# A change to a kernel

A Trainium2 kernel in Tile for eight cores. Each change is traced through the code before it is run; then its result is given, and at the end why.

## The inputs

From the reference program:

~~~python
kernel_name = 'mk_seq_preln_d2_jaxref_r8_7814f9'
~~~

The reference program's inputs, by name, type and shape, before any split over the cores:

~~~text
L0_attn_x: bfloat16 [8, 512, 128]
L0_attn_w: bfloat16 [384, 128]
L0_attn_w_out: bfloat16 [128, 128]
L0_ffn_router_w: bfloat16 [8, 128]
L0_ffn_w1: bfloat16 [8, 128, 512]
L0_ffn_b1: bfloat16 [8, 512]
L0_ffn_w2: bfloat16 [8, 512, 128]
L0_ffn_b2: bfloat16 [8, 128]
L1_attn_w_attn: bfloat16 [128, 144]
L1_attn_w_proj: bfloat16 [128, 128]
L1_ffn_w_freq_real: bfloat16 [128, 128]
L1_ffn_w_freq_imag: bfloat16 [128, 128]
L1_ffn_bias: bfloat16 [128]
~~~

## The kernel

This version passes the check below.

~~~python
import numpy as np
import ml_dtypes
import concourse.bass as bass
from concourse import mybir
F32 = mybir.dt.float32
BF = mybir.dt.bfloat16
ALU = mybir.AluOpType
ACT = mybir.ActivationFunctionType
AX = mybir.AxisListType
SCALE = float(1.0 / np.sqrt(8.0))
CAP = 129
ROUNDS = 3
def input_shard_spec():
    return {"L0_attn_x": (("core_a", "core_b", "hbm"), None, None)}
def _consts():
    n = 128
    i = np.arange(n)
    ident = np.eye(n)
    tri = (i[:, None] <= i[None, :]).astype(np.float64)
    ones = np.ones((n, n))
    blk = (i[:, None] // 8 == i[None, :] // 8).astype(np.float64)
    blk16 = (i[:, None] // 16 == i[None, :] // 16).astype(np.float64)
    ang = 2 * np.pi * ((i[:, None] * i[None, :]) % n) / n
    c, s = np.cos(ang), np.sin(ang)
    tri64 = np.zeros((n, n))
    tri64[:, :64] = (i[:, None] % 64 <= np.arange(64)[None, :])
    cen = np.eye(n) - 1.0 / n
    return np.concatenate([ident, tri, ones, blk, blk16, c, s, -s, tri64, cen], axis=1).astype(ml_dtypes.bfloat16)
def _fconsts():
    p = np.arange(128)
    hm = ((p[:, None] // 8) % 4 == np.arange(4)[None, :]).astype(np.float32)
    kk = ((p % 16) + 1).astype(np.float32)[:, None]
    iota9 = np.broadcast_to(np.arange(-1, 8, dtype=np.float32)[None, :], (128, 9))
    m16 = (np.arange(32)[None, :] // 16 == (p[:, None] % 32) // 16).astype(np.float32)
    selc = ((p[:, None] // 16 == np.arange(8)[None, :]) & (p[:, None] % 16 == 0)).astype(np.float32)
    mh = np.full((128, 4), -0.5, np.float32)
    return np.concatenate([hm, kk, selc, mh, np.eye(128, dtype=np.float32), np.ones((128, 128), np.float32), iota9, m16], axis=1).astype(np.float32)
def kernel(tc, ins, outs):
    nc = tc.nc
    out = outs[0]
    V, S, P, G = nc.vector, nc.scalar, nc.tensor, nc.gpsimd
    cdram = nc.inline_tensor(_consts(), name="cbf")
    fdram = nc.inline_tensor(_fconsts(), name="cf32")
    S.preload_act_table_set("natural_log_exp_and_others")
    with tc.sbuf_pool(name="c", bufs=1) as cp, tc.sbuf_pool(name="w", bufs=2) as wp, \
            tc.psum_pool(name="ps", bufs=1) as pp:
        xb = cp.tile([128, 4, 128], BF, name="xb")
        xv = ins["L0_attn_x"][:, :, :].rearrange("b (c p) d -> p (b c) d", p=128)
        nc.sync.dma_start(out=xb[:, 0:2, :], in_=xv[:, 0:2, :])
        nc.scalar.dma_start(out=xb[:, 2:4, :], in_=xv[:, 2:4, :])
        cs = cp.tile([128, 10 * 128], BF, name="cs")
        nc.sync.dma_start(out=cs[:], in_=cdram[:, :])
        w0 = cp.tile([128, 3, 128], BF, name="w0")
        nc.scalar.dma_start(out=w0[:], in_=ins["L0_attn_w"][:, :].rearrange("(k p) d -> p k d", p=128))
        cf = cp.tile([128, 314], F32, name="cf")
        nc.sync.dma_start(out=cf[:], in_=fdram[:, :])
        wout = cp.tile([128, 128], BF, name="wout")
        nc.sync.dma_start(out=wout[:], in_=ins["L0_attn_w_out"][:, :])
        rw = cp.tile([8, 128], BF, name="rw")
        nc.sync.dma_start(out=rw[:], in_=ins["L0_ffn_router_w"][:, :])
        W1r = [cp.tile([128, 4, 512], BF, name=f"w1r{g}") for g in range(2)]
        W1b = [cp.tile([128, 4, 512], BF, name=f"w1b{g}") for g in range(2)]
        W1 = [cp.tile([128, 4, 512], BF, name=f"w1_{g}") for g in range(2)]
        W2 = [cp.tile([128, 4, 4, 128], BF, name=f"w2_{g}") for g in range(2)]
        w1d = ins["L0_ffn_w1"]
        wat = cp.tile([128, 144], BF, name="wat")
        nc.sync.dma_start(out=wat[:], in_=ins["L1_attn_w_attn"][:, :])
        wpr = cp.tile([128, 128], BF, name="wpr")
        nc.sync.dma_start(out=wpr[:], in_=ins["L1_attn_w_proj"][:, :])
        wfr = cp.tile([128, 2, 128], BF, name="wfr")
        nc.sync.dma_start(out=wfr[:, 0, :], in_=ins["L1_ffn_w_freq_real"][:, :])
        nc.sync.dma_start(out=wfr[:, 1, :], in_=ins["L1_ffn_w_freq_imag"][:, :])
        fb = cp.tile([128, 128], BF, name="fb")
        nc.sync.dma_start(out=fb[:], in_=ins["L1_ffn_bias"].rearrange("(o d) -> o d", o=1).to_broadcast([128, 128]))
        for g in range(2):
            es = slice(4 * g, 4 * g + 4)
            nc.sync.dma_start(out=W1r[g][:], in_=w1d[es, :, :].rearrange("e d h -> d e h"))
            nc.sync.dma_start(out=W1b[g][:], in_=w1d[es, 127, :][None, :, :].to_broadcast([128, 4, 512]))
            nc.sync.dma_start(out=W1[g][127:128, :, :], in_=ins["L0_ffn_b1"][es, :][None, :, :])
        for g in range(2):
            es = slice(4 * g, 4 * g + 4)
            nc.sync.dma_start(out=W2[g][:], in_=ins["L0_ffn_w2"][es, :, :].rearrange("e (p k) d -> p e k d", k=4))
        b2 = cp.tile([8, 128], BF, name="b2")
        nc.sync.dma_start(out=b2[:], in_=ins["L0_ffn_b2"][:, :])
        ident, tri, ones, blk, blk16, Cc, Sc, Sn, tri64, cen = (cs[:, 128 * i:128 * i + 128] for i in range(10))
        tri64 = tri64[:, 0:64]
        hm = cf[:, 0:4]
        kk = cf[:, 4:5]
        selc = cf[:, 5:13]
        mh = cf[:, 13:17]
        idf = cf[:, 17:145]
        onesf = cf[:, 145:273]
        iota9 = cf[:, 273:282]
        m16 = cf[:, 282:314]
        def mm(shape=(128, 512), dt=F32):
            return pp.tile(list(shape), dt, name="mm", tag="ch", bufs=3)
        def wt(shape=(128, 512)):
            return pp.tile(list(shape), F32, name="wt", tag="w", bufs=1)
        def unit(shape=(128, 2, 4, 128)):
            return pp.tile(list(shape), F32, name="u", tag="u", bufs=2)
        def sm(shape, dt=F32, name="t", bufs=4):
            return wp.tile(list(shape), dt, name=name, tag=name, bufs=bufs)
        xn1 = cp.tile([128, 4, 128], BF, name="xn1")
        xn2 = cp.tile([128, 4, 128], BF, name="xn2")
        G.memset(xn2[:, :, 127:128], 1.0)
        xnT = cp.tile([128, 4, 128], BF, name="xnT")
        kTx = cp.tile([128, 4, 128], BF, name="kTx")
        kTm = [cp.tile([128, 4, 128], BF, name=f"kTm{i}") for i in range(4)]
        Kt = cp.tile([128, 4, 128], BF, name="Kt")
        Vt = cp.tile([128, 4, 128], BF, name="Vt")
        qsT = cp.tile([128, 4, 128], BF, name="qsT")
        x1 = cp.tile([128, 4, 128], F32, name="x1")
        x2 = cp.tile([128, 4, 128], F32, name="x2")
        xn2T = cp.tile([128, 4, 128], BF, name="xn2T")
        sc = cp.tile([128, 4, 8], F32, name="sc")
        Va = cp.tile([128, 4, 9], BF, name="Va")
        G.memset(Va[:], 1.0)
        def stats(srcs):
            k = len(srcs)
            mv = sm([128, k, 2], name=f"mv{k}")
            for i, s in enumerate(srcs):
                st = sm([128, 6], name="st")
                V.bn_stats(out=st[:], in_=s)
                V.bn_aggr(out=mv[:, i, :], in_=st[:])
            return mv
        def ln(srcs, dsts, n=128, mv=None):
            k = len(srcs)
            mv = mv or stats(srcs)
            ve = sm([128, k], name=f"ve{k}")
            V.tensor_scalar(out=ve[:, :, None], in0=mv[:, :, 1:2], scalar1=1e-5, scalar2=None, op0=ALU.add)
            rs = sm([128, k], name=f"rs{k}")
            G.tensor_tensor(out=rs[:], in0=ve[:], in1=mh[:, 0:k], op=ALU.pow)
            for i, (s, d) in enumerate(zip(srcs, dsts or [])):
                V.tensor_scalar(out=d[:, 0:n], in0=s[:, 0:n], scalar1=mv[:, i, 0:1], scalar2=rs[:, i:i + 1], op0=ALU.subtract, op1=ALU.mult)
            return mv, ve, rs
        def transp(srcs, dst, eng):
            t = mm((128, 4, 128), BF)
            for i, s in enumerate(srcs):
                P.transpose(t[:, i, :], s, ident)
            (S.copy if eng is S else V.tensor_copy)(out=dst, in_=t[:, 0:len(srcs), :])
        wT = cp.tile([128, 3, 128], BF, name="wT")
        transp([w0[:, k, :] for k in range(3)], wT[:], S)
        rq = cp.tile([128, 4, 16], F32, name="rq")
        HF = [dict(hf=h, c2=slice(2 * h, 2 * h + 2), cc=[2 * h, 2 * h + 1]) for h in range(2)]
        def p1_ln(H):
            ln([xb[:, c, :] for c in H["cc"]], [xn1[:, c, :] for c in H["cc"]])
        def p1_proj(H):
            c2 = H["c2"]
            transp([xn1[:, c, :] for c in H["cc"]], xnT[:, c2, :], S)
            m = mm()
            P.matmul(m[:, 0:256], lhsT=wT[:, 1, :], rhs=xnT[:, c2, :].rearrange("p a b -> p (a b)"), start=True, stop=True)
            u = H["u"] = unit((128, 2, 512))
            for i, c in enumerate(H["cc"]):
                P.matmul(u[:, i, 0:384], lhsT=xnT[:, c, :], rhs=wT[:].rearrange("p a b -> p (a b)"), start=True, stop=True)
            S.activation(out=kTx[:, c2, :].rearrange("p a b -> p (a b)"), in_=m[:, 0:256], func=ACT.Exp, scale=SCALE)
        def p1_soft(H):
            c2, u = H["c2"], H["u"]
            ke = sm([128, 2, 128], BF, name="ke", bufs=2)
            S.activation(out=ke[:], in_=u[:, :, 128:256], func=ACT.Exp, scale=SCALE)
            q3 = u[:, :, 0:128].rearrange("p c (h l) -> p c h l", l=8)
            qm = sm([128, 2, 16], name="qm", bufs=2)
            V.tensor_reduce(out=qm[:], in_=q3, axis=AX.X, op=ALU.max)
            qe = H["qe"] = sm([128, 2, 16, 8], name="qe", bufs=2)
            V.tensor_tensor(out=qe[:], in0=q3, in1=qm[:, :, :, None].to_broadcast([128, 2, 16, 8]), op=ALU.subtract)
            V.tensor_scalar(out=Kt[:, c2, :], in0=ke[:], scalar1=1e-6, scalar2=None, op0=ALU.add)
            S.activation(out=qe[:], in_=qe[:], func=ACT.Exp, scale=SCALE)
            S.copy(out=Vt[:, c2, :], in_=u[:, :, 256:384])
        def p1_norm(H):
            c2, qe = H["c2"], H["qe"]
            kn = mm()
            for i, c in enumerate(H["cc"]):
                for c3 in range(c + 1):
                    P.matmul(kn[:, i * 128:(i + 1) * 128], lhsT=(tri if c3 == c else ones), rhs=Kt[:, c3, :], start=(c3 == 0), stop=(c3 == c))
            lk = H["lk"] = sm([128, 256], name="lk", bufs=2)
            S.activation(out=lk[:], in_=kn[:, 0:256], func=ACT.Ln)
            S.activation(out=lk[:], in_=lk[:], func=ACT.Exp, scale=-1.0)
            for i in range(4):
                V.tensor_scalar(out=kTm[i][:, c2, :], in0=kTx[:, c2, :], scalar1=1e-6, scalar2=hm[:, i:i + 1], op0=ALU.add, op1=ALU.mult)
            qs = sm([128, 2, 128], BF, name="qs", bufs=2)
            V.tensor_tensor(out=qs[:].rearrange("p a b -> p (a b)"), in0=qe[:].rearrange("p c h l -> p (c h l)"), in1=lk[:], op=ALU.mult)
            transp([qs[:, i, :] for i in range(2)], qsT[:, c2, :], S)
            qsum = sm([128, 2, 16], name="qsum", bufs=2)
            V.tensor_reduce(out=qsum[:], in_=qe[:], axis=AX.X, op=ALU.add)
            V.reciprocal(out=rq[:, c2, :], in_=qsum[:])
        for st in (p1_ln, p1_proj, p1_soft, p1_norm):
            for H in HF:
                st(H)
        lk = HF[1]["lk"]
        dum = cp.tile([1, 2], F32, name="dum")
        rwd = cp.tile([8, 128], F32, name="rwd")
        rwh = cp.tile([8, 2, 128], BF, name="rwh")
        rw127 = cp.tile([8, 1], F32, name="rw127")
        G.tensor_copy(out=rw127[:], in_=rw[:, 127:128])
        G.tensor_scalar(out=rwd[:], in0=rw[:], scalar1=rw127[:, 0:1], scalar2=None, op0=ALU.subtract)
        G.tensor_copy(out=rwh[:, 0, :], in_=rwd[:])
        G.tensor_tensor(out=rwh[:, 1, :], in0=rwd[:], in1=rwh[:, 0, :], op=ALU.subtract)
        t = mm((128, 4, 128), BF)
        rwT = cp.tile([128, 2, 8], BF, name="rwT")
        for i in range(2):
            P.transpose(t[:, i, 0:8], rwh[:, i, :], ident[0:8, 0:8])
        V.tensor_copy(out=rwT[:], in_=t[:, 0:2, 0:8])
        for e in range(8):
            G.tensor_tensor(out=W1[e // 4][0:127, e % 4, :], in0=W1r[e // 4][0:127, e % 4, :], in1=W1b[e // 4][0:127, e % 4, :], op=ALU.subtract)
        def l0_units(H):
            H["A"] = []
            for c in H["cc"]:
                A = wp.tile([128, 4, 4, 128], BF, name="A", tag="A", bufs=5)
                H["A"].append(A)
                for g in range(2):
                    u = unit()
                    for i in range(4):
                        for jj in range(2):
                            j = 2 * g + jj
                            P.matmul(u[:, jj, i, :], lhsT=kTm[i][32 * j:32 * j + 32, c, :], rhs=qsT[32 * j:32 * j + 32, c, :], start=True, stop=True)
                    uf = u[:].rearrange("p j i t -> p (j i) t")
                    af = A[:, 2 * g:2 * g + 2, :, :].rearrange("p j i t -> p (j i) t")
                    tm = tri[:, None, :].to_broadcast([128, 8, 128])
                    if g == 0 and c == H["cc"][0]:
                        V.tensor_tensor(out=af, in0=uf, in1=tm, op=ALU.mult)
                    else:
                        S.copy(out=af, in_=uf)
                        if H["hf"] == 0:
                            V.tensor_tensor(out=af, in0=af, in1=tm, op=ALU.mult)
                        else:
                            G.affine_select(out=af, in_=af, pattern=[[0, 8], [1, 128]], compare_op=ALU.is_ge, fill=0.0, base=0, channel_multiplier=-1)
        def l0_out(H):
            hf, c2 = H["hf"], H["c2"]
            st = wt((128, 4, 128))
            n0 = 0 if hf else 1
            for k in range(n0, 2):
                c = 2 * hf + k
                for c3 in range(c):
                    P.matmul(st[:, k, :], lhsT=Kt[:, c3, :], rhs=Vt[:, c3, :], start=(c3 == 0), stop=(c3 == c - 1))
            Sb = sm([128, 2, 128], BF, name="Sb", bufs=2)
            V.tensor_tensor(out=Sb[:, n0:, :], in0=st[:, n0:2, :], in1=blk[:, None, :].to_broadcast([128, 2 - n0, 128]), op=ALU.mult)
            y = wt((128, 2, 128))
            first = True
            for ci in range(2):
                c = 2 * hf + ci
                if ci >= n0:
                    P.matmul(y[:, ci, :], lhsT=qsT[:, c, :], rhs=Sb[:, ci, :], start=first, stop=False, skip_group_check=True)
                    first = False
                for h in range(16):
                    P.matmul(y[:, ci, 8 * h:8 * h + 8], lhsT=H["A"][ci][:, h // 4, h % 4, :], rhs=Vt[:, c, 8 * h:8 * h + 8], start=first, stop=(h == 15), skip_group_check=True)
                    first = False
            yb = sm([128, 2, 128], BF, name="yb2", bufs=2)
            V.tensor_tensor(out=yb[:].rearrange("p c (h l) -> p c h l", l=8), in0=y[:].rearrange("p c (h l) -> p c h l", l=8), in1=rq[:, c2, :, None].to_broadcast([128, 2, 16, 8]), op=ALU.mult)
            yT = sm([128, 2, 128], BF, name="yT2", bufs=2)
            transp([yb[:, 0, :], yb[:, 1, :]], yT[:], V if hf else S)
            m = mm((128, 2, 128))
            for ci in range(2):
                P.matmul(m[:, ci, :], lhsT=ident, rhs=xb[:, 2 * hf + ci, :], start=(ci == 0), stop=False, skip_group_check=True)
            for ci in range(2):
                P.matmul(m[:, ci, :], lhsT=yT[:, ci, :], rhs=wout[:], start=False, stop=True, skip_group_check=True)
            H["mv"] = stats([m[:, ci, :] for ci in range(2)])
            S.copy(out=x1[:, c2, :], in_=m[:])
        scr = cp.tile([128, 4, 8, 16], F32, name="scr")
        def router(H):
            hf, c2, cc_ = H['hf'], H['c2'], H['cc']
            ln([x1[:, c, :] for c in cc_], [xn2[:, c, :] for c in cc_], n=127, mv=H['mv'])
            transp([xn2[:, c, :] for c in cc_], xn2T[:, c2, :], V if hf else S)
            m = mm()
            for i, c in enumerate(cc_):
                for k in range(2):
                    P.matmul(m[:, 8 * i:8 * i + 8], lhsT=xn2T[:, c, :], rhs=rwT[:, k, :], start=(k == 0), stop=(k == 1))
            lg = m[:, 0:16].rearrange("p (c e) -> p c e", e=8)
            rm = sm([128, 2], name="rm")
            V.tensor_reduce(out=rm[:], in_=lg, axis=AX.X, op=ALU.max)
            z = sm([128, 2, 8], name="z")
            V.tensor_tensor(out=z[:], in0=lg, in1=rm[:, :, None].to_broadcast([128, 2, 8]), op=ALU.subtract)
            S.activation(out=z[:], in_=z[:], func=ACT.Tanh, scale=0.5)
            dn = sm([128, 2, 8], name="dn")
            V.tensor_scalar(out=dn[:], in0=z[:], scalar1=-1.0, scalar2=1.0, op0=ALU.mult, op1=ALU.add)
            V.reciprocal(out=dn[:], in_=dn[:])
            V.scalar_tensor_tensor(out=z[:], in0=z[:], scalar=1.0, in1=dn[:], op0=ALU.add, op1=ALU.mult)
            V.tensor_reduce(out=rm[:], in_=z[:], axis=AX.X, op=ALU.add)
            V.reciprocal(out=rm[:], in_=rm[:])
            V.tensor_tensor(out=sc[:, c2, :], in0=z[:], in1=rm[:, :, None].to_broadcast([128, 2, 8]), op=ALU.mult)
            V.tensor_copy(out=scr[:, c2, :, :], in_=sc[:, c2, :, None].to_broadcast([128, 2, 8, 16]))
            for c in cc_:
                P.transpose(pT[:, c * 128:(c + 1) * 128], scr[:, c, :, :].rearrange("p e k -> p (e k)"), idf)
            V.tensor_copy(out=pr[:, hf * 256:hf * 256 + 256], in_=pT[:, hf * 256:hf * 256 + 256])
        wkm = cp.tile([128, 4, 4, 4, 8], BF, name="wkm")
        G.memset(wkm[:], 0.0)
        for i in range(4):
            G.tensor_copy(out=wkm[:, i, :, i, :], in_=wat[:, None, 128:136].to_broadcast([128, 4, 8]))
        AT = cp.tile([128, 128], BF, name="AT")
        BT = cp.tile([128, 128], BF, name="BT")
        Mf = cp.tile([128, 128], BF, name="Mf")
        m = mm()
        P.matmul(m[:, 0:128], lhsT=wfr[:, 0, :], rhs=Cc, start=True, stop=False)
        P.matmul(m[:, 0:128], lhsT=wfr[:, 1, :], rhs=Sc, start=False, stop=True)
        S.mul(AT[:], m[:, 0:128], 1.0 / 128)
        m = mm()
        P.matmul(m[:, 0:128], lhsT=wfr[:, 1, :], rhs=Cc, start=True, stop=False)
        P.matmul(m[:, 0:128], lhsT=wfr[:, 0, :], rhs=Sn, start=False, stop=True)
        S.mul(BT[:], m[:, 0:128], 1.0 / 128)
        m = mm()
        P.matmul(m[:, 0:128], lhsT=AT[:], rhs=Cc, start=True, stop=False)
        P.matmul(m[:, 0:128], lhsT=BT[:], rhs=Sn, start=False, stop=True)
        S.copy(out=Mf[:], in_=m[:, 0:128])
        Mc = cp.tile([128, 128], BF, name="Mc")
        m = mm()
        P.matmul(m[:, 0:128], lhsT=cen, rhs=Mf[:], start=True, stop=True)
        S.copy(out=Mc[:], in_=m[:, 0:128])
        wpT = cp.tile([128, 1, 128], BF, name="wpT")
        transp([wpr[:]], wpT[:], S)
        WP = cp.tile([128, 2, 128], BF, name="WP")
        G.tensor_copy(out=WP[:, 0, :], in_=wpr[:])
        m = mm()
        P.matmul(m[:, 0:128], lhsT=wpT[:, 0, :], rhs=Mc[:], start=True, stop=True)
        S.copy(out=WP[:, 1, :], in_=m[:, 0:128])
        l0_units(HF[0])
        l0_out(HF[0])
        l0_units(HF[1])
        S.activation(out=dum[:, 0:1], in_=HF[1]['A'][1][0:1, 2, 0, 0:1], func=ACT.Gelu)
        l0_out(HF[1])
        pr = cp.tile([128, 512], F32, name="pr")
        pT = wt()
        router(HF[0])
        router(HF[1])
        hT = [[cp.tile([128, 4, 256], BF, name=f"hT{e}_{hf}") for hf in range(2)] for e in range(8)]
        def gelu(hf, fill=None, last=None):
            xr = xn2T[:, 2 * hf:2 * hf + 2, :].rearrange("p a b -> p (a b)")
            for e in range(8):
                u = unit((128, 4, 256))
                w1e = W1[e // 4][:, e % 4, :].rearrange("d (p k) -> d k p", k=4)
                for k in range(4):
                    P.matmul(u[:, k, :], lhsT=w1e[:, k, :], rhs=xr, start=True, stop=True)
                S.activation(out=hT[e][hf][:], in_=u[:], func=ACT.Gelu)
                if last and e == 7:
                    last()
                for f in (fill or [])[:6]:
                    f()
                if fill:
                    del fill[:6]
        tk = pT
        gelu(0)
        CH = [None] * 4
        def moe_mm(c, gs=(0, 1), lazy=False):
            if c != 2:
                us = [(mm if c == 0 or (c, g) == (1, 0) else wt)((128, 4, 128))[:] if g in gs else None for g in range(2)]
            else:
                u = unit((128, 8, 128))
                us = [u[:, 0:4, :], u[:, 4:8, :]]
            def one(g, e, k):
                P.matmul(us[g][:, e, :], lhsT=hT[4 * g + e][c // 2][:, k, (c % 2) * 128:(c % 2) * 128 + 128], rhs=W2[g][:, e, k, :], start=(k == 0), stop=(k == 3))
            todo = [(g, e, k) for g in gs for e in range(4) for k in range(4)]
            if lazy:
                return us, [lambda a=a: one(*a) for a in todo]
            for a in todo:
                one(*a)
            return us
        junk = cp.tile([128, 512], F32, name="junk")
        junk2 = cp.tile([128, 512], F32, name="junk2")
        w = 1.0 / 17.0
        lo = None
        th = sm([128, 1], name="th")
        V.tensor_scalar(out=th[:], in0=kk, scalar1=w, scalar2=None, op0=ALU.mult)
        for r in range(ROUNDS):
            w2 = w / 17.0
            cnt = sm([128, 1], name="cnt")
            V.tensor_scalar(out=junk[:], in0=pr[:], scalar1=th[:, 0:1], scalar2=None, op0=ALU.is_ge, op1=ALU.add, accum_out=cnt[:])
            cT = sm([128, 32], name="cT")
            V.transpose(out=cT[:], in_=cnt[:, 0:1].to_broadcast([128, 32]))
            cM = sm([128, 32], name="cM")
            n = sm([128, 1], name="n")[:]
            V.scalar_tensor_tensor(out=cM[:], in0=cT[:], scalar=CAP - 0.5, in1=m16, op0=ALU.is_ge, op1=ALU.mult, accum_out=n)
            base = sm([128, 1], name="base")
            last = r == ROUNDS - 1
            if lo is None:
                V.tensor_scalar(out=base[:], in0=kk, scalar1=w2, scalar2=None, op0=ALU.mult)
            elif last:
                V.tensor_scalar(out=base[:], in0=lo[:], scalar1=w, scalar2=None, op0=ALU.add)
            else:
                V.tensor_scalar(out=base[:], in0=kk, scalar1=w2, scalar2=lo[:, 0:1], op0=ALU.mult, op1=ALU.add)
            th = sm([128, 1], name="th")
            V.scalar_tensor_tensor(out=th[:], in0=n, scalar=w, in1=base[:], op0=ALU.mult, op1=ALU.add)
            lo2 = sm([128, 1], name="lo")
            if lo is None:
                V.tensor_scalar(out=lo2[:], in0=n, scalar1=w, scalar2=None, op0=ALU.mult)
            elif not last:
                V.scalar_tensor_tensor(out=lo2[:], in0=n, scalar=w, in1=lo[:], op0=ALU.mult, op1=ALU.add)
            lo = lo2
            w = w2
        hi = th
        cnh = sm([128, 1], name="cnt")
        V.scalar_tensor_tensor(out=junk[:], in0=pr[:], scalar=hi[:, 0:1], in1=pr[:], op0=ALU.is_lt, op1=ALU.mult)
        V.tensor_scalar(out=junk2[:], in0=pr[:], scalar1=hi[:, 0:1], scalar2=None, op0=ALU.is_ge, op1=ALU.add, accum_out=cnh[:])
        m8 = sm([128, 8], name="m8")
        V.max(out=m8[:], in_=junk[:])
        oh9 = sm([128, 9], name="oh9")
        G.tensor_scalar(out=oh9[:], in0=iota9, scalar1=cnh[:, 0:1], scalar2=CAP - 1.0, op0=ALU.add, op1=ALU.is_equal)
        oh = sm([128, 8], name="oh")
        G.tensor_tensor(out=oh[:], in0=oh9[:, 0:8], in1=oh9[:, 1:9], op=ALU.add)
        thf = sm([128, 1], name="thf")
        oh2 = sm([128, 8], name="oh2")
        V.scalar_tensor_tensor(out=oh2[:], in0=oh[:], scalar=0.5, in1=m8[:], op0=ALU.mult, op1=ALU.mult, accum_out=thf[:])
        thD = sm([128, 8], name="thD")
        V.tensor_scalar(out=thD[:], in0=selc, scalar1=thf[:, 0:1], scalar2=None, op0=ALU.mult)
        m = tk[:, 64:72]
        us0, q0 = moe_mm(0, lazy=True)
        us1, q1 = moe_mm(1, (0,), lazy=True)
        fill = q0 + q1
        with tc.manual_schedule(engines={mybir.EngineType.PE}):
            gelu(1, fill, lambda: P.matmul(m, lhsT=onesf, rhs=thD[:], start=True, stop=True))
            for f in fill:
                f()
        gates = cp.tile([128, 4, 8], F32, name="gates")
        gatb = cp.tile([128, 4, 8], BF, name="gatb")
        msk = cp.tile([128, 4, 8], F32, name="msk")
        V.tensor_tensor(out=msk[:], in0=sc[:], in1=m[:, None, :].to_broadcast([128, 4, 8]), op=ALU.is_ge)
        V.tensor_tensor(out=gates[:], in0=sc[:], in1=msk[:], op=ALU.mult)
        G.tensor_copy(out=gatb[:], in_=gates[:])
        gTb = cp.tile([8, 4, 128], BF, name="gTb")
        S.activation(out=dum[:, 1:2], in_=hT[7][1][0:1, 0, 0:1], func=ACT.Exp)
        def moe_gT(c):
            ch = CH[c] = pp.tile([128, 512], F32, name="ch", tag="ch", bufs=3)
            gT = ch[:].bitcast(BF)[0:8, 800:928]
            P.transpose(gT, gatb[:, c, :], ident)
            V.tensor_copy(out=gTb[:, c, :], in_=gT)
        TB = [None] * 4
        def moe_gate(c, us, gs=(0, 1)):
            if TB[c] is None:
                TB[c] = sm([128, 8, 128], BF, name="tb", bufs=3)
            tb = TB[c]
            for g in gs:
                if g and c in (1, 2):
                    for e in range(4, 8):
                        S.activation(out=tb[:, e, :], in_=us[1][:, e - 4, :], func=ACT.Copy, scale=gates[:, c, e:e + 1])
                else:
                    V.tensor_tensor(out=tb[:, 4 * g:4 * g + 4, :], in0=us[g], in1=gates[:, c, 4 * g:4 * g + 4, None].to_broadcast([128, 4, 128]), op=ALU.mult)
        def moe_acc(c):
            ch = CH[c]
            P.matmul(ch[:, 0:128], lhsT=gTb[:, c, :], rhs=b2[:], start=True, stop=False, skip_group_check=True)
            for e in range(8):
                P.matmul(ch[:, 0:128], lhsT=ident, rhs=TB[c][:, e, :], start=False, stop=(e == 7), skip_group_check=True)
            V.tensor_tensor(out=x2[:, c, :], in0=ch[:, 0:128], in1=x1[:, c, :], op=ALU.add)
            LN3[c] = ln([x2[:, c, :]], [xn3[:, c, :]])
        LN3 = [None] * 4
        xn3 = cp.tile([128, 4, 128], BF, name="xn3")
        xn3T = cp.tile([128, 4, 128], BF, name="xn3T")
        q1T = cp.tile([128, 4, 128], BF, name="q1T")
        k1m = cp.tile([128, 4, 4, 128], BF, name="k1m")
        wid = [128, 128, 128, 130]
        og = [cp.tile([128, wid[c]], BF, name=f"og{c}") for c in range(4)]
        every = [cp.tile([128, 8, wid[c]], BF, name=f"every{c}") for c in range(4)]
        G.memset(og[3][:, 128:130], 0.0)
        fs = cp.tile([128, 5], F32, name="fs")
        xM = cp.tile([128, 4, 128], F32, name="xM")
        def prep_T(c):
            xT = CH[c][:].bitcast(BF)[:, 800:928]
            P.transpose(xT, xn3[:, c, :], ident)
            V.tensor_copy(out=xn3T[:, c, :], in_=xT)
        def prep_qk(c):
            ch = CH[c]
            mv, ve, rs = LN3[c]
            P.matmul(ch[:, 144:272], lhsT=wat[:, 0:128], rhs=xn3T[:, c, :], start=True, stop=True, skip_group_check=True)
            m2 = wt((128, 4, 128))
            for i in range(4):
                P.matmul(m2[:, i, :], lhsT=wkm[:, i, :, :, :].rearrange("p a b c -> p (a b c)"), rhs=xn3T[:, c, :], start=True, stop=True)
            P.matmul(ch[:, 480:488], lhsT=xn3T[:, c, :], rhs=wat[:, 136:144], start=True, stop=True, skip_group_check=True)
            P.matmul(ch[:, 272:400], lhsT=xn3T[:, c, :], rhs=Mc[:], start=True, stop=True, skip_group_check=True)
            V.tensor_copy(out=q1T[:, c, :], in_=ch[:, 144:272])
            (S.copy if c == 0 else V.tensor_copy)(out=k1m[:, c, :, :], in_=m2[:])
            V.tensor_copy(out=Va[:, c, 0:8], in_=ch[:, 480:488])
            sd = sm([128, 1], name="sd")
            V.tensor_tensor(out=sd[:], in0=ve[:], in1=rs[:], op=ALU.mult)
            V.tensor_scalar(out=xM[:, c, :], in0=ch[:, 272:400], scalar1=sd[:, 0:1], scalar2=None, op0=ALU.mult)
        U = [(c, sb, g) for c in range(4) for sb in [c] + list(range(c)) for g in range(2)]
        N = len(U)
        PT = [None] * N
        def score(n, shift=None):
            c, sb, g = U[n]
            u = unit()
            for i in range(4):
                for jj in range(2):
                    j = 2 * g + jj
                    P.matmul(u[:, jj, i, :], lhsT=k1m[32 * j:32 * j + 32, sb, i, :], rhs=q1T[32 * j:32 * j + 32, c, :], start=True, stop=shift is None, skip_group_check=shift is not None)
            if shift:
                for jj in range(2):
                    for i in range(4):
                        P.matmul(u[:, jj, i, :], lhsT=shift[0][:, 8 * g + 4 * jj + i, :], rhs=shift[1][:], start=False, stop=True, skip_group_check=True)
            Pt = PT[n] = wp.tile([128, 8, 128], BF, name="Pt", tag="Pt", bufs=8)
            S.activation(out=Pt[:], in_=u[:].rearrange("p j i t -> p (j i) t"), func=ACT.Exp, scale=SCALE)
            if sb == c:
                if g == 0 or shift:
                    G.affine_select(out=Pt[:], in_=Pt[:], pattern=[[0, 8], [1, 128]], compare_op=ALU.is_ge, fill=0.0, base=0, channel_multiplier=-1)
                else:
                    V.tensor_tensor(out=Pt[:], in0=Pt[:], in1=tri[:, None, :].to_broadcast([128, 8, 128]), op=ALU.mult)
        def av(n):
            c, sb, g = U[n]
            first = n == U.index((c, c, 0))
            last = n + 1 == N or U[n + 1][0] != c
            for k in range(8):
                h = 8 * g + k
                P.matmul(CH[c][:, 9 * h:9 * h + 9], lhsT=PT[n][:, k, :], rhs=Va[:, sb, :], start=first and k == 0, stop=last, skip_group_check=True)
            if last:
                y9 = CH[c][:, 0:144].rearrange("p (h n) -> p h n", n=9)
                rd = sm([128, 16], name="rd")
                V.reciprocal(out=rd[:, :, None], in_=y9[:, :, 8:9])
                j16 = sm([128, 16], name="j16")
                V.scalar_tensor_tensor(out=j16[:, :, None], in0=rd[:, :, None], scalar=1.0, in1=y9[:, :, 8:9], op0=ALU.mult, op1=ALU.max, accum_out=fs[:, c:c + 1])
                yb = YB[c] = sm([128, 128], BF, name="yb", bufs=2)
                V.tensor_tensor(out=yb[:].rearrange("p (h l) -> p h l", l=8), in0=y9[:, :, 0:8], in1=rd[:, :, None].to_broadcast([128, 16, 8]), op=ALU.mult)
        YB, YT = [None] * 4, [None] * 4
        def tail_T(c):
            yT = YT[c] = sm([128, 128], BF, name="yT", bufs=2)
            yTp = CH[c][:].bitcast(BF)[:, 800:928]
            P.transpose(yTp, YB[c][:], ident)
            V.tensor_copy(out=yT[:], in_=yTp)
        def tail_P(c, og=og):
            m = CH[c][:, 144:400]
            P.matmul(m, lhsT=YT[c][:], rhs=WP[:].rearrange("p a b -> p (a b)"), start=True, stop=True, skip_group_check=True)
            x3 = sm([128, 128], name="x3", bufs=2)
            V.tensor_tensor(out=x3[:], in0=m[:, 0:128], in1=x2[:, c, :], op=ALU.add)
            mv, ve, rs = ln([x3[:]], None)
            x3b = sm([128, 128], name="x3b", bufs=2)
            G.tensor_tensor(out=x3b[:], in0=x3[:], in1=fb[:], op=ALU.add)
            z = sm([128, 128], name="z4", bufs=2)
            V.tensor_tensor(out=z[:], in0=m[:, 128:256], in1=xM[:, c, :], op=ALU.add)
            V.scalar_tensor_tensor(out=og[c][:, 0:128], in0=z[:], scalar=rs[:, 0:1], in1=x3b[:], op0=ALU.mult, op1=ALU.add)
        ov = out[:, :, :].rearrange("b (c p) d -> c p b d", p=128)
        with tc.collective(replica_groups=[list(range(8))], shared_outs=[t[:] for t in every], sems=4) as cc:
            def send(c):
                cc.remote_dma_broadcast_einops(every[c][:], og[c][:], remote_sem=cc.sems[c], repeat="R p f -> S p R f")
                cc.wait_inc(cc.sems[c], 16, acquire=[every[c][:]])
                nc.sync.dma_start(out=ov[c, :, 0:4, :], in_=every[c][:, 0:4, 0:128])
                (nc.scalar if c == 3 else nc.sync).dma_start(out=ov[c, :, 4:8, :], in_=every[c][:, 4:8, 0:128])
            def run(todo):
                for f in todo:
                    f()
            def flag_topk():
                nsel = sm([128, 1], name="cnt")
                V.tensor_scalar(out=junk[:], in0=pr[:], scalar1=thf[:, 0:1], scalar2=None, op0=ALU.is_ge, op1=ALU.add, accum_out=nsel[:])
                V.tensor_scalar(out=fs[:, 4:5], in0=nsel[:], scalar1=float(CAP), scalar2=1e36, op0=ALU.not_equal, op1=ALU.mult)
            def flag_out():
                with nc.allow_low_precision("a flag"):
                    V.tensor_reduce(out=og[3][:, 128:129], in_=fs[:], axis=AX.X, op=ALU.add)
            with tc.manual_schedule(engines={mybir.EngineType.PE}):
                moe_gate(0, us0)
                u1_, q1b = moe_mm(1, (1,), lazy=True)
                us1[1] = u1_[1]
                run(q1b)
                moe_gT(0)
                moe_gate(1, us1)
                moe_acc(0)
                moe_gT(1)
                us2, q2 = moe_mm(2, lazy=True)
                run(q2[:12])
                moe_acc(1)
                run(q2[12:20])
                prep_T(0)
                run(q2[20:28])
                prep_qk(0)
                run(q2[28:])
                moe_gate(2, us2)
                prep_T(1)
                score(0)
                prep_qk(1)
                moe_gT(2)
                score(1)
                moe_acc(2)
                us3 = [None, None]
                def w3(g):
                    u_, q = moe_mm(3, (g,), lazy=True)
                    us3[g] = u_[g]
                    run(q)
                    moe_gate(3, us3, (g,))
                X = {0: [lambda: w3(0)],
                     1: [lambda: prep_T(2)],
                     2: [lambda: av(0), lambda: av(1), lambda: prep_qk(2)],
                     3: [lambda: tail_T(0), lambda: w3(1)],
                     4: [lambda: av(2), lambda: av(4), lambda: tail_P(0), lambda: send(0)],
                     5: [lambda: av(3), lambda: av(5)],
                     6: [lambda: tail_T(1), lambda: moe_gT(3), lambda: moe_acc(3)],
                     7: [lambda: tail_P(1), lambda: send(1)],
                     8: [lambda: av(6), lambda: av(8), lambda: prep_T(3)],
                     9: [lambda: av(7), lambda: av(9), lambda: prep_qk(3), flag_topk],
                     12: [lambda: tail_T(2)],
                     13: [lambda: tail_P(2), lambda: send(2)],
                     14: [lambda: av(12), lambda: av(14)],
                     15: [lambda: av(13), lambda: av(15)],
                     19: [lambda: av(19), lambda: tail_T(3), flag_out, lambda: tail_P(3), lambda: send(3)]}
                for n in (10, 11, 16, 17, 18):
                    X[n] = [lambda n=n: av(n)]
                for n in range(N):
                    if n + 2 < N:
                        score(n + 2)
                    run(X[n])
        m = mm((128, 8))
        P.matmul(m[0:1, :], lhsT=ones[:, 0:1], rhs=every[3][:, :, 128], start=True, stop=True)
        ok8 = cp.tile([1, 8], F32, name="ok8")
        okn = cp.tile([1, 1], F32, name="okn")
        V.tensor_scalar(out=ok8[:], in0=m[0:1, :], scalar1=1e30, scalar2=None, op0=ALU.is_lt, op1=ALU.add, accum_out=okn[:])
        safe = nc.values_load(okn[:].bitcast(mybir.dt.int32))
        def redo():
            V.tensor_copy(out=junk[:], in_=pr[:])
            for r in range(17):
                m8 = sm([128, 8], name="m8")
                V.max(out=m8[:], in_=junk[:])
                if r == 16:
                    V.memset(m8[:, 1:8], -1.0)
                V.match_replace(out=junk[:], in_to_replace=m8[:], in_values=junk[:], imm_value=-2.0)
            V.tensor_tensor(out=junk2[:], in0=junk[:], in1=pr[:], op=ALU.not_equal)
            t = unit((128, 4, 128))
            for c in range(4):
                P.transpose(t[:, c, :], junk2[:, c * 128:(c + 1) * 128], idf)
            V.tensor_copy(out=msk[:], in_=t[:].rearrange("p c (e k) -> p c e k", k=16)[:, :, :, 0])
            V.tensor_tensor(out=gates[:], in0=sc[:], in1=msk[:], op=ALU.mult)
            G.tensor_copy(out=gatb[:], in_=gates[:])
            neg = cp.tile([128, 128], BF, name="neg")
            G.memset(neg[:], 0.0)
            G.affine_select(out=neg[:], in_=neg[:], pattern=[[-1, 128]], compare_op=ALU.is_ge, fill=-1e30, base=0, channel_multiplier=1)
            sel = cp.tile([16, 16, 128], BF, name="sel")
            G.tensor_copy(out=sel[:], in_=ident[0:16, 0:16, None].to_broadcast([16, 16, 128]))
            og2 = [cp.tile([128, 128], BF, name=f"og2{c}") for c in range(4)]
            for c in range(4):
                u = unit((128, 8, 128))
                us = [u[:, 0:4, :], u[:, 4:8, :]]
                for e in range(8):
                    for k in range(4):
                        P.matmul(u[:, e, :], lhsT=hT[e][c // 2][:, k, (c % 2) * 128:(c % 2) * 128 + 128], rhs=W2[e // 4][:, e % 4, k, :], start=(k == 0), stop=(k == 3))
                TB[c] = None
                moe_gT(c)
                moe_gate(c, us)
                moe_acc(c)
                prep_T(c)
                prep_qk(c)
                mx = sm([128, 16], name="mx")
                nk = (c + 1) * 128
                for h in range(0, 16, 2):
                    j = h // 4
                    u = unit((128, 2, 512))
                    for s in range(2):
                        P.matmul(u[:, s, 0:nk].rearrange("p (a b) -> p a b", b=128), lhsT=q1T[32 * j:32 * j + 32, c, :], rhs=k1m[32 * j:32 * j + 32, 0:c + 1, h % 4 + s, :], start=True, stop=False, skip_group_check=True)
                        P.matmul(u[:, s, nk - 128:nk], lhsT=ident, rhs=neg[:], start=False, stop=True, skip_group_check=True)
                    V.tensor_reduce(out=mx[:, h:h + 2], in_=u[:, :, 0:nk], axis=AX.X, op=ALU.max)
                nm = sm([128, 16], BF, name="nm", bufs=2)
                V.tensor_scalar(out=nm[:], in0=mx[:], scalar1=-1.0, scalar2=None, op0=ALU.mult)
                t = wt((128, 128))
                nt = t[:].bitcast(BF)[0:16, 0:128]
                P.transpose(nt, nm[:], ident)
                nmT = sm([16, 128], BF, name="nmT", bufs=2)
                V.tensor_copy(out=nmT[:], in_=nt)
                for n in range(N):
                    if U[n][0] == c:
                        score(n, (sel, nmT))
                        av(n)
                tail_T(c)
                tail_P(c, og2)
            with tc.collective(replica_groups=[list(range(8))], shared_outs=[t[:, :, 0:128] for t in every], sems=1) as cc:
                for c in range(4):
                    cc.remote_dma_broadcast_einops(every[c][:, :, 0:128], og2[c][:], remote_sem=cc.sems[0], repeat="R p f -> S p R f")
                cc.wait_inc(cc.sems[0], 64, acquire=[t[:, :, 0:128] for t in every])
            for c in range(4):
                nc.sync.dma_start(out=ov[c, :, :, :], in_=every[c][:, :, 0:128])
        with tc.If(safe != 0x41000000, preferred_fallthrough_block=False):
            redo()
~~~

## The check

Each version is built for the chip and then run in the instruction-level simulator with its race detector on. The run must end, and the outputs must be finite and agree with the reference within bounds. A version can fail by a data race, a semaphore race, a deadlock, NaN or inf, wrong values, a read of memory that it has not written, or a refusal by the build. The simulator fills memory that was never written with NaN and refuses most reads of bytes that still belong to an earlier tile. Tile gives a tile its slot at its first write; tiles of one tag take their slots in the order in which the code first writes them, while other ready work may be reordered; a deadlock over slots is found when the kernel is built. The race detector takes semaphore waits and drains, with what follows from them, as order. Queue order serves between TensorE's matmuls and transposes, except in the row-tile case below; on another engine it does not order a compute instruction's write after an earlier compute instruction's read, whatever the distance. It also counts as data races, when nothing orders them, two engines on one PSUM bank and 32-partition quadrant, reads included; two matmuls from different row tiles of one tiling mode into one bank and quadrant; and two Pool instructions in which different Q7 cores both read or both write the same 16 partitions, the cores being counted from each operand's start partition. A wait on an engine's compute instruction covers its earlier compute instructions. Most reads of SBUF or PSUM bytes last written under another tensor's name are refused, padding included.

## Change 1, to the kernel above

~~~diff
--- before.py
+++ after.py
@@ -655,5 +655,5 @@
                 cc.wait_inc(cc.sems[0], 64, acquire=[t[:, :, 0:128] for t in every])
             for c in range(4):
                 nc.sync.dma_start(out=ov[c, :, :, :], in_=every[c][:, :, 0:128])
-        with tc.If(safe != 0x41000000, preferred_fallthrough_block=False):
+        with tc.If(safe != 0x41000001, preferred_fallthrough_block=False):
             redo()
~~~

### Trace

1. The diff has one hunk. The condition of `tc.If` changes from `safe != 0x41000000` to `safe != 0x41000001`. No tile, tag, semaphore or shape changes. The hunk decides only whether `redo()` executes.

2. Value of `safe`. `ok8` takes `is_lt 1e30` over eight sums `m[0:1, :]`, and `accum_out=okn` adds the eight results. With healthy flags okn = 8.0, whose bits are 0x41000000. The count can only be an integer from 0 to 8, and 0x41000001 is no such float. The condition is therefore true on every core, so `redo()` runs everywhere. Before the change it was skipped whenever all flags were good.

3. Do the cores agree on the branch? Each reads `every[3][:, :, 128]`, gathered from all eight cores, and the condition is true for any count. All enter, so the second collective has all its peers.

4. Is the top-k of `redo` the same selection? Sixteen rounds replace 8 values each, and the last sets `m8[:, 1:8]` to -1 and replaces one: 16·8 + 1 = 129 = CAP. The main path puts `thf` halfway between ranks 129 and 130, so it selects 129 too. `not_equal` yields the mask. Four fp32 transposes fill 4·128·4 = 2048 bytes, one bank, and `[..., 0]` takes one of 16 equal copies. Values agree.

5. Stale or unwritten reads? `hT`, `W2`, `sc`, `pr`, `x1` and `b2` are bufs=1 tiles written in the main path. `neg`, `sel` and `og2` are written before use: `neg` by memset and `affine_select`, `sel` by `G.tensor_copy`, `og2[c]` by `tail_P(c, og2)`. `TB[c] = None` forces a fresh tile. `CH[c]` is newly allocated in `moe_gT`. Nothing missing is found.

6. The max loop. For h=0, j=0: `q1T[0:32]` against `k1m[0:32, 0:c+1, 0+s, :]` into bank s, then `lhsT=ident` with K=128 into the last 128 columns. For h=14, j=3 the first operand starts at partition 96. Within one bank only one 32-row tile writes, followed by a full-array matmul, which is another tiling mode. This place does not meet the stated row-tile rule.

7. `score(n, (sel, nmT))`, which the main path never calls with a shift. `unit()` is [128, 2, 4, 128] fp32, so index jj is one 2 KiB bank. First loop: `lhsT=k1m[32*j:32*j+32, ...]`, j = 2g+jj, K=32, row tile at 32j. Second loop: `lhsT=shift[0][:, 8*g+4*jj+i, :]`, where `sel` is [16, 16, 128], so K=16 starting at partition 0. The array is addressed in 32-row strips, and the Trainium skill's TensorE page says the row position follows the SBUF start partition. K=16 fits the strip at row 0.

8. By hand, c=0, g=0. Bank jj=0: the k1m matmuls come from row tile 0 and the shift from row tile 0, the same tile. Bank jj=1: `u[:, 1, i, :]` is written by row tile 32 and then, with `start=False`, by row tile 0. For g=1: bank 0 gets rows 64 then 0, bank 1 gets rows 96 then 0. Output partitions are 0-127 in all, so every quadrant is shared.

9. Does something order these pairs? Both are TensorE instructions, with no explicit wait or drain and no other engine's access to `u` between the loops; `S.activation` reads `u` only after both. Could queue order serve? The Trainium skill's PSUM page says different row tiles cannot access one bank at the same time and that software must synchronise them. The check's queue order between TensorE instructions excludes row tiles too. In the main path each bank of a unit sees a single j, so the clash does not arise there.

10. Is K=16 surely the 32-row mode? The builder's tile-size choice is not printed. A 16-row operand sized to the smallest strip gives it; if it were taken as the full array, the mode would differ and the pair would be exempt. That is the remaining doubt.

11. Other places. `every[c]` is rewritten under a second collective with `shared_outs`, and `wait_inc(..., 64)` matches 4·16. The shift cancels in the softmax, head index 8g+4jj+i = 4j+i matches `mx`, and values stay sound.

12. Weighing: the branch is certainly taken, top-k and numerics hold, and the first fault expected is the cross-row-tile write into one PSUM bank in the shifted `score`. The forecast is a data race, with the 16-row tile size the uncertainty.

Verdict before the run: it fails with a data race (chance of passing: 35 in 100).

### Result

The version failed with a data race.

~~~text
concourse.bass_interp.WorkerRaceCondition: Worker process crashed during simulation: 1 (exit code 1), 2 (exit code 1), 3 (exit code 1), 4 (exit code 1), 5 (exit code 1), 6 (exit code 1), 7 (exit code 1), 8 (exit code 1)
Worker 1 raised bass_rust.PsumBankConflict: PSUM bank conflict (core 0): PE WRITE(u_1866) and the earlier PE WRITE(u_1866) both use PSUM bank 5, partitions 0-31, and nothing orders them: the earlier instruction is PE instruction #1797 and engine PE is only synchronized with PE instructions through #1785. PSUM collision: two Tensor Engine matmuls from different row tiles (stationary operands at SBUF partitions 64 and 0, tiling mode 32x128) write the same PSUM bank quadrant (partitions 0-127 and 0-127) without ordering. The PE array runs different row tiles of one tiling mode concurrently; on tr [cut]
Prior Instruction I-1873 :  PE Matmult out=[dt.float32@u_1866_set+384:[[1024, 128], [1, 128]]] in=[dt.bfloat16@q1T_842_set+32768:[[512, 32], [1, 128]], dt.bfloat16@k1m_843_set+131456:[[2048, 32], [1, 128]]] start_tensor_calc=True stop_tensor_calc=False tile_size=(32, 128) tile_position=(64, 0) ldweights=False  layer=timed_kernel
Current Instruction I-1875 :  PE Matmult out=[dt.float32@u_1866_set:[[1024, 128], [1, 128]]] in=[dt.bfloat16@nmT_1836_set:[[128, 16], [1, 128]], dt.bfloat16@sel_1703_set+1024:[[2048, 16], [1, 128]]] start_tensor_calc=False stop_tensor_calc=True tile_size=(32, 128) tile_position=(0, 0) ldweights=False  layer=timed_kernel
Prior Instruction Traceback:
File "kernel.py", line 659, in kernel
redo()
File "kernel.py", line 648, in redo
score(n, (sel, nmT))
File "kernel.py", line 479, in score
P.matmul(u[:, jj, i, :], lhsT=k1m[32 * j:32 * j + 32, sb, i, :], rhs=q1T[32 * j:32 * j + 32, c, :], start=True, stop=shift is None, skip_group_check=s
~~~

## Trying a fix

Steps 7 to 9 found it: stationary partitions 64 and 0, mode 32x128, bank 5 of `u_1866`, in g=1. Spanning all 128 rows leaves that mode, as `neg` does. Also in `score`, each `start=True` clears the bank's written-bits, so shifts would overwrite i=0..2; only i=0 may start.

~~~diff
--- before.py
+++ after.py
@@ -477,5 +477,5 @@
                 for jj in range(2):
                     j = 2 * g + jj
-                    P.matmul(u[:, jj, i, :], lhsT=k1m[32 * j:32 * j + 32, sb, i, :], rhs=q1T[32 * j:32 * j + 32, c, :], start=True, stop=shift is None, skip_group_check=shift is not None)
+                    P.matmul(u[:, jj, i, :], lhsT=k1m[32 * j:32 * j + 32, sb, i, :], rhs=q1T[32 * j:32 * j + 32, c, :], start=shift is None or i == 0, stop=shift is None, skip_group_check=shift is not None)
             if shift:
                 for jj in range(2):
@@ -613,6 +613,6 @@
             G.memset(neg[:], 0.0)
             G.affine_select(out=neg[:], in_=neg[:], pattern=[[-1, 128]], compare_op=ALU.is_ge, fill=-1e30, base=0, channel_multiplier=1)
-            sel = cp.tile([16, 16, 128], BF, name="sel")
-            G.tensor_copy(out=sel[:], in_=ident[0:16, 0:16, None].to_broadcast([16, 16, 128]))
+            sel = cp.tile([128, 16, 128], BF, name="sel")
+            G.tensor_copy(out=sel[:], in_=ident[:, 0:16, None].to_broadcast([128, 16, 128]))
             og2 = [cp.tile([128, 128], BF, name=f"og2{c}") for c in range(4)]
             for c in range(4):
@@ -642,6 +642,7 @@
                 nt = t[:].bitcast(BF)[0:16, 0:128]
                 P.transpose(nt, nm[:], ident)
-                nmT = sm([16, 128], BF, name="nmT", bufs=2)
-                V.tensor_copy(out=nmT[:], in_=nt)
+                nmT = sm([128, 128], BF, name="nmT", bufs=2)
+                V.memset(nmT[:], 0.0)
+                V.tensor_copy(out=nmT[0:16, :], in_=nt)
                 for n in range(N):
                     if U[n][0] == c:
~~~

The shift becomes a K=128 matmul, the pairing that the max loop already ran at c=0 before the message. Rows 16 to 127 of `sel` and `nmT` are zero, so nothing is added and no NaN enters. Bytes per partition are unchanged. With one start per bank the scores survive the shift. Remaining risk: later stretches of `redo` and its collective have not yet run, and a further fault may show there. A pass is the likelier outcome. Chance of passing: 76 in 100.

The patched version passed the check.

The run confirms that the row-tile pair is gone and that the output which `redo()` writes agrees with the reference within the bounds; it was not run on a chip. The patch cures the fault and keeps the forced branch; it writes no explicit wait and adds one memset for each of the four values of `c`. The `start` hunk was not tested alone. "only i=0 may start" holds for this loop order; completing each shift before the next start would also serve.

## Why change 1 failed

The PSUM page of the Trainium skill decides the case: software must keep writes from different row tiles of one tiling mode out of one bank and quadrant at the same time, and queue order does not do so. Before the change the skipped branch protected these lines. The fault is real on a chip: for such pairs the page reports error 1004 at four or more fp32 columns per matmul, and these matmuls write 128.

The trace in hindsight. The forecast of a data race was right. Steps 7 to 9 decided it, and step 8 lists the reported pair ("bank 0 gets rows 64 then 0"). Step 10's doubt is settled by `tile_size=(32, 128)`: 16 rows take the 32-row mode. Recounted and right: okn 0 to 8, 16·8+1=129, 2048 bytes, 4·16=64; that wait is only declared and holds this core's later accesses of `every`.

Step 11's "The shift cancels in the softmax" and "values stay sound", and step 12's "numerics hold", are wrong by the PSUM page. The second loop comes after four `start=True` matmuls per bank, each of which clears the written-bits of the whole bank. The shifts for i=0 to 2 would therefore overwrite their scores, and only i=3 would add. No run showed this separately: the patched version changes the starts and the row tiles together.

To carry over. When a change makes a dormant branch run, trace its matmuls by row tile, bank and quadrant: two from different row tiles of one tiling mode into one bank and quadrant need an order that the queue does not give, or must be rearranged so that they no longer clash, as the full-height operand does here. Then follow the written-bits: a later start in the same bank and quadrant clears those of sums still open.
